# A change to a kernel

A Trainium2 kernel in raw Bass. Each change is traced through the code before it is run; then its result is given, and at the end why.

## The inputs

The reference program's inputs, by name, type and shape:

~~~text
x: float32 [32, 64, 256]
cond_256: float32 [32, 64]
mask_SxS_bk1: bool [64, 64]
L0_cond_Wq: float32 [256, 256]
L0_cond_Wk: float32 [256, 256]
L0_cond_Wv: float32 [256, 256]
L0_cond_Wo: float32 [256, 256]
L0_cond_rms_scale: float32 [256]
L0_cond_Wc: float32 [512, 64]
L0_cond_bc: float32 [512]
L0_ffn_router_w: float32 [8, 256]
L0_ffn_w1: float32 [8, 1024, 256]
L0_ffn_b1: float32 [8, 1024]
L0_ffn_w2: float32 [8, 256, 1024]
L0_ffn_b2: float32 [8, 256]
L1_cond_rms_w: float32 [256]
L1_cond_wg_W: float32 [256, 8]
L1_cond_wg_b: float32 [8]
L1_cond_gg_W: float32 [64, 8]
L1_cond_gg_b: float32 [8]
L1_cond_W1: float32 [8, 256, 512]
L1_cond_b1: float32 [8, 512]
L1_cond_W2: float32 [8, 512, 512]
L1_cond_b2: float32 [8, 512]
L1_cond_W3: float32 [8, 512, 256]
L1_cond_b3: float32 [8, 256]
L1_ffn_norm_w: float32 [256]
L1_ffn_wq: float32 [256, 2048]
L1_ffn_keys: float32 [8, 64, 2, 128]
L1_ffn_expert_down: float32 [4096, 256]
L1_ffn_expert_up: float32 [4096, 256]
~~~

## The kernel

This version passes the check below. Parts that the changes do not touch are left out, as marked.

~~~python
from contextlib import ExitStack
import numpy as np
import concourse.bass as bass
from concourse import mybir
F32 = mybir.dt.float32
BF16 = mybir.dt.bfloat16
U32 = mybir.dt.uint32
I32 = mybir.dt.int32
U8 = mybir.dt.uint8
ALU = mybir.AluOpType
ACT = mybir.ActivationFunctionType
AX = mybir.AxisListType
P = 128
BATCH, SEQ, D = 32, 64, 256
TOK = BATCH * SEQ
NT = TOK // P
KD = D // P
HEADS, DH = 16, 16
COND = 64
NE, TOPK = 8, 2
F0 = 1024
M1 = 512
GT = TOPK * NT + NE - 1
PH, PKEYS, PDK = 8, 64, 128
PE_N = PKEYS * PKEYS
BIG = 1e30
ROUND = 1.5 * 2 ** 23
REG = 4096
NA = 4
NG = TOK // 512
NC, G2, SUB = PE_N // P, 2 * P, 16
GROUPS = TOK // G2
SPLIT = 4
PART = PE_N // SPLIT
BLOCKS = [(0, 1, 16), (1, 1, 8), (2, 2, 5), (4, 4, 3), (8, 8, 1)]
FIRST = [0] * 17
# ... lines 37 to 39 left out
NCAND = FIRST[16]
class Own:
    def __init__(self, sem):
        self.sem, self.n = sem, 0
    def up(self):
        self.n += 1
        return self.sem, 1
class Space:
    pass
def bcast(a, names, shape, /, **sizes):
    return a.rearrange(names, **sizes).to_broadcast(shape)
def memory(nc, root):
    m = Space()
    def sb(name, shape, dt=F32):
        return root.enter_context(nc.sbuf_tensor(name, shape, dt))
    m.banks = root.enter_context(nc.psum_tensor("banks", [P, 8, 512], F32))
# ... lines 56 to 81 left out
    m.rows_in = nc.dram_tensor("rows_in", [TOK, D], F32, kind="Internal").ap()
    m.rows_out = nc.dram_tensor("rows_out", [GT * P, D], F32, kind="Internal").ap()
# ... lines 84 to 102 left out
    m.before = sb("before", [P, NT, NE])
# ... lines 104 to 120 left out
    def carver(at):
        def carve(*shape):
            nonlocal at
            n = int(np.prod(shape))
            piece, at = m.weights[:, at:at + n], at + n
            if len(shape) == 1:
                return piece
            names = " ".join(f"d{j}" for j in range(len(shape)))
            return piece.rearrange(f"p ({names}) -> p {names}", **{f"d{j}": shape[j] for j in range(len(shape))})
        return carve
# ... lines 131 to 154 left out
    carve = carver(0)
    m.hid = carve(NC, G2)
    m.hidf = m.hid.rearrange("p c t -> p (c t)")
    m.wqp = m.hidf[:, 0:4096].rearrange("p (g n) -> p g n", g=2 * PH)
    m.keyp = m.hidf[:, 4096:5120].rearrange("p (g n) -> p g n", g=2 * PH)
    m.mixb2 = [m.hidf[:, 5120 + n * D:5120 + (n + 1) * D] for n in range(8)]
    m.downT = carve(KD, PE_N)
    m.up = carve(NC, D)
    m.wkey = carve(KD, 2 * PH * PKEYS)
    m.xnT = carve(KD, TOK)
    m.iotax = carve(P * SUB // 2).bitcast(BF16).rearrange("p (a t) -> p a t", t=SUB)
    attf = m.att[:, :, :].rearrange("p n d -> p (n d)")
    m.lo, m.hi, m.hw = [], [], []
    for n in range(2):
        o = n * 2048
        m.lo.append(attf[:, o:o + 1024].bitcast(BF16).rearrange("p (a t) -> p a t", t=SUB))
        m.hi.append(attf[:, o + 1024:o + 1280].bitcast(BF16).rearrange("p (a t) -> p a t", t=SUB))
        m.hw.append(attf[:, o + 1280:o + 2048].bitcast(BF16).rearrange("p (m a t) -> p m a t", m=3, t=SUB))
    m.sims, m.rest = [m.ht[0][:, :], m.tokens4[:, :]], m.ht[1][:, :]
    s0, s1 = m.hs[0][:, :], m.hs[1][:, :]
# ... lines 175 to 177 left out
    m.j16 = s0[:, 640:768].bitcast(U32)
    m.packs = s1[:, 0:384]
    m.di = s1[:, 384:512].bitcast(BF16).rearrange("p (s m h) -> p s m h", s=2, m=16)
    m.key_f = s1[:, 512:768]
    m.i1h = s1[:, 768:832].bitcast(BF16)
    m.i2h = s1[:, 832:896].bitcast(BF16)
    m.q_h = s1[:, 896:960].bitcast(BF16)
    m.cand = m.ybias_f[:, 0:432].rearrange("p (h j) -> p h j", h=PH)
    m.cand2 = m.ybias_f[:, 432:864].rearrange("p (h j) -> p h j", h=PH)
    lk = m.ybias_f[:, 864:2048].bitcast(BF16)
    edges = [m.thr[:, :, :].rearrange("p e m -> p (e m)").bitcast(BF16), m.xg[1][:, P * 3 // 2:D].bitcast(BF16)]
    m.ta, m.tm, m.td = (a.rearrange("p (m h) -> p m h", h=PH) for a in (edges[0][:, 0:P], edges[0][:, P:2 * P], edges[1]))
    m.cmp = carve(16 * P // 2).bitcast(BF16).rearrange("p (m n) -> p m n", m=16)
    m.prod = lk[:, 0:2048].rearrange("p (m n) -> p m n", m=16)
    m.prod2 = m.rest.bitcast(BF16).rearrange("p (m n) -> p m n", m=16)
    m.jh = lk[:, 2048:2176]
    m.bh = lk[:, 2176:2304]
    m.turn = [m.xg[0][:, n * P:(n + 1) * P].bitcast(BF16).rearrange("p (a n) -> p a n", a=2) for n in range(2)]
    m.wpart = [m.xg[1 + n][:, 0:P * 3 // 2].bitcast(BF16).rearrange("p (a n) -> p a n", a=3) for n in range(2)]
    m.wres = m.rest[:, 512:768].rearrange("p (a n) -> p a n", a=2)
    m.sum8 = m.ybias_f[:, 0:512].bitcast(BF16).rearrange("p (m n) -> p m n", m=8)
    return m
SEMAPHORES = """
dve_own act_own pool_own
consts hmask_ready vbd_zero iotax_ready
ld_wq ld_wkvo ld_xt0 ld_xt1 ld_mask ld_x ld_small ld_w0 ld_w1 ld_rows ld_bias ld_keys ld_down ld_up
qk_proj qk_copied kbd_made v_proj v_copied scored masked nmx_ready exps_done rsum_read probs_ready
turned_p pts_copied weighed ots_copied out_proj att_kept squared
ssq_scaled sqrt_done ones_set cond_wide mod_done att_modulated att_turned xnt_copied logits_done
score_ready summed counted placed rows_ready inverse_summed slots_ready tiles_ready inverse_ready gate_diff gate_exp gate_ready
ld_xg0 ld_xg1 ld_xg2 st_ys0 st_ys1
x_turned xgt_copied h_done h_copied_dve h_copied_act h_turned bcol_ready h_gelu y_done ys_ready
ld_mix0 ld_mix1 ld_mix2 ld_mix3 ld_mix4 ld_mix5 ld_mix6 ld_mix7 mixed
wgr_ready cond_gate x1_turned smx_ready gate_soft
xb_turned xbt_copied h1_done h1_copied h1_turned h1_relu h2_done h2_copied h2_turned h2_relu y1_done ys1_ready bcol1_ready
wkey_done wkey_copied scaled_n n_turned xn_ready
sims_done sims_copied sims_taken packs_ready packs_turned w_copied turn_copied rest_taken kept hot_ready g_done weighed_hid
hid_done gelu_done out0_done out1_done out_added ld_store
""".split()
def semaphores(nc, root):
    return {n: root.enter_context(nc.semaphore(n)) for n in SEMAPHORES}
def constants_pool(e, m, s, own):
    e.memset(m.ident[:, :], 0.0).then_inc(*own.up())
    e.wait_ge(own.sem, own.n)
    e.affine_select(out=m.ident[:, :], in_=m.ident[:, :], compare_op=ALU.not_equal,
                    fill=1.0, base=0, pattern=[[-1, P]], channel_multiplier=1)
    e.memset(m.ones[:, :], 1.0).then_inc(*own.up())
    e.wait_ge(own.sem, own.n)
    e.affine_select(out=m.lower[:, :], in_=m.ones[:, :], compare_op=ALU.is_gt,
                    fill=0.0, base=0, pattern=[[1, P]], channel_multiplier=-1)
    e.iota(m.iota16[:, :, :], [[0, NE], [P, 16]], base=0, channel_multiplier=0, allow_small_or_imprecise_dtypes=True)
    e.iota(m.iotap[:, :], [[1, P]], base=0, channel_multiplier=0, allow_small_or_imprecise_dtypes=True)
    e.iota(m.token_t[:, :], [[P, NT]], base=0, channel_multiplier=0, allow_small_or_imprecise_dtypes=True)
    e.iota(m.token_p[:, :], [[0, 1]], base=0, channel_multiplier=1, allow_small_or_imprecise_dtypes=True)
    e.iota(m.iota8[:, :, :], [[0, NT], [1, NE]], base=0, channel_multiplier=0, allow_small_or_imprecise_dtypes=True)
    e.iota(m.iotag[:, :, :], [[1, GT], [0, NE]], base=0, channel_multiplier=0,
           allow_small_or_imprecise_dtypes=True).then_inc(s["consts"], 1)
    e.memset(m.hmask[:, :, :], 1.0).then_inc(*own.up())
    e.wait_ge(own.sem, own.n)
    e.affine_select(out=m.hmask[:, :, 0], in_=m.hmask[:, :, 0], compare_op=ALU.is_ge, fill=0.0,
                    base=0, pattern=[[-DH, 8]], channel_multiplier=1).then_inc(*own.up())
    e.wait_ge(own.sem, own.n)
    e.affine_select(out=m.hmask[:, :, 0], in_=m.hmask[:, :, 0], compare_op=ALU.is_ge, fill=0.0,
                    base=DH - 1, pattern=[[DH, 8]], channel_multiplier=-1).then_inc(s["hmask_ready"], 1)
    for vs in m.vbd:
        for v in vs:
            e.memset(v, 0.0).then_inc(s["vbd_zero"], 1)
def load_l0(e, m, s, io, x):
    w = m.weights[:, x * REG:(x + 1) * REG]
    e.dma_start(w[:, 0:2048].rearrange("p (c f) -> p c f", c=KD),
                io["w1T"][x].rearrange("(c p) f -> p c f", p=P)).then_inc(s["ld_w0"], 16)
    e.dma_start(w[:, 2048:4096].rearrange("p (c f) -> p c f", c=F0 // P),
                io["w2T"][x].rearrange("(c p) f -> p c f", p=P)).then_inc(s["ld_w0"], 16)
def load_l1(e, m, s, io, x):
    w = m.weights[:, x * REG:(x + 1) * REG]
    e.dma_start(w[:, 0:1024].rearrange("p (c f) -> p c f", c=KD),
                io["W1"][x].rearrange("(c p) f -> p c f", p=P)).then_inc(s["ld_w1"], 16)
    e.dma_start(w[:, 1024:3072].rearrange("p (c f) -> p c f", c=M1 // P),
                io["W2"][x].rearrange("(c p) f -> p c f", p=P)).then_inc(s["ld_w1"], 16)
    e.dma_start(w[:, 3072:4096].rearrange("p (c f) -> p c f", c=M1 // P),
                io["W3"][x].rearrange("(c p) f -> p c f", p=P)).then_inc(s["ld_w1"], 16)
def loads_sp(e, m, s, io):
# ... lines 260 to 270 left out
    for dst, src in ((m.rw[:, :, :], rows(io["routerT"])), (m.wgw[:, :, :], rows(io["wg_W"])),
# ... lines 272 to 274 left out
                     (m.gg1[COND:COND + 1, :], io["gg_b"]), (m.gg1[COND + 1:COND + 2, :], io["wg_b"]),
                     (m.ybias[:, :, :], bcast(io["b2"], "(a e) d -> a e d", [P, NE, D], a=1)),
                     (m.modw[0:COND, :], io["wcT"]), (m.modw[COND:COND + 1, :], io["bc"]),
                     (m.rsbc[:, :], io["rms_scale"].to_broadcast([P, D]))):
# ... lines 279 to 283 left out
B_S, B_T, B_O, B_W = 0, 2, 5, 6
PROJ = (4, 7)
def attention_sp(e, m, s, io):
    for g in range(2, NG):
        e.wait_ge(s["v_proj"], 2 * (4 * (g - 2) + 3) + 2)
        e.dma_start(m.xt[g % 2][:, :, :], io["xT"][:, g * 512:(g + 1) * 512].rearrange("(c p) t -> p c t", p=P)
                    ).then_inc(s[f"ld_xt{g % 2}"], 16)
def attention_pe(e, m, s):
    banks, ident = m.banks, m.ident
    taken, turn = [None, None], 0
    def projection_bank(sem, value):
        nonlocal turn
        turn += 1
        before, taken[turn % 2] = taken[turn % 2], (s[sem], value)
        if before:
            e.wait_ge(*before)
        return PROJ[turn % 2]
    def queries_keys(g, part):
        w, c = (m.wq, m.wk)[part // KD], part % KD
        b = projection_bank("qk_copied", 4 * g + part + 1)
        if part == 0:
            if g == 0:
                e.wait_ge(s["ld_wq"], 16)
            e.wait_ge(s[f"ld_xt{g % 2}"], 16 * (g // 2 + 1))
        if g == 0 and part == KD:
            e.wait_ge(s["ld_wkvo"], 48)
        for k in range(KD):
            i = e.matmul(banks[:, b, :], w[:, k, c * P:(c + 1) * P], m.xt[g % 2][:, k, :], start=(k == 0), stop=(k == KD - 1))
        i.then_inc(s["qk_proj"], 1)
    def values(i):
        xg, tl = m.xt[(i // 4) % 2], (i % 4) * P
        for bb in range(2):
            t0 = tl + bb * SEQ
            vb = projection_bank("v_copied", 2 * i + bb + 1)
            for par in range(2):
                for k in range(KD):
                    q = e.matmul(banks[par * SEQ:(par + 1) * SEQ, vb, 0:P], xg[:, k, t0:t0 + SEQ],
                                 m.wv[:, k, par * P:(par + 1) * P], start=(k == 0), stop=(k == KD - 1))
            q.then_inc(s["v_proj"], 1)
    def scores(i):
        g, tl = i // 4, (i % 4) * P
        e.wait_ge(s["kbd_made"], i + 1)
        if i > 0:
            e.wait_ge(s["masked"], i)
        for bb in range(2):
            for c in range(KD):
                q = e.matmul(banks[bb * SEQ:(bb + 1) * SEQ, B_S + c, :], m.qt[g % 2][:, c, tl + bb * SEQ:tl + (bb + 1) * SEQ],
                             m.kbd[bb][:, c, :, :].rearrange("p h t -> p (h t)"), start=True, stop=True)
        q.then_inc(s["scored"], 1)
    def turned_probabilities(i):
        e.wait_ge(s["probs_ready"], i + 1)
        if i > 0:
            e.wait_ge(s["pts_copied"], i)
        for hp in range(8):
            q = e.transpose(banks[:, B_T + hp // 4, (hp % 4) * P:(hp % 4 + 1) * P],
                            m.prb[i % 2][:, 2 * hp:2 * hp + 2, :].rearrange("p h t -> p (h t)"), ident[:, :])
        q.then_inc(s["turned_p"], 1)
    def weigh_values(i):
        e.wait_ge(s["pts_copied"], i + 1)
        e.wait_ge(s["v_copied"], 2 * i + 2)
        if i > 0:
            e.wait_ge(s["ots_copied"], i)
        for bb in range(2):
            for hp in range(8):
                r, c = 32 * (hp % 4), (hp // 4) * P
                q = e.matmul(banks[r:r + 32, B_O, c + bb * SEQ:c + (bb + 1) * SEQ], m.vbd[i % 3][bb][:, hp, :],
                             m.pts[:, hp, bb * SEQ:(bb + 1) * SEQ], start=True, stop=True, tile_position=(0, r))
        q.then_inc(s["weighed"], 1)
    def output(i):
        e.wait_ge(s["ots_copied"], i + 1)
        if i > 0:
            e.wait_ge(s["att_kept"], i)
        for c in range(KD):
            q = e.matmul(banks[:, B_W, 0:D], m.ots[:, c, :], m.wo[:, c, :], start=(c == 0), stop=(c == KD - 1))
        q.then_inc(s["out_proj"], 1)
# ... lines 359 to 379 left out
def attention_dve(e, m, s, own):
    banks = m.banks
    e.wait_ge(s["ld_mask"], 32)
    e.tensor_scalar(m.mneg[:, 0, :], m.mask8, -BIG, None, ALU.mult)
    e.tensor_scalar(m.scm[0][:, 0, :], m.mask8, -1.0, 1.0, ALU.mult, ALU.add).then_inc(*own.up())
    e.wait_ge(own.sem, own.n)
    e.tensor_reduce(m.valid[:, 0:1], m.scm[0][:, 0, :], AX.X, ALU.max).then_inc(*own.up())
    e.wait_ge(own.sem, own.n)
    e.reciprocal(m.valid[:, 1:2], m.valid[:, 0:1]).then_inc(*own.up())
    e.wait_ge(own.sem, own.n)
    e.tensor_tensor(m.valid[:, 2:3], m.valid[:, 0:1], m.valid[:, 1:2], ALU.mult).then_inc(*own.up())
    e.wait_ge(own.sem, own.n)
    e.wait_ge(s["hmask_ready"], 1)
    def keys(i):
        g, tl = i // 4, (i % 4) * P
        e.wait_ge(s["qk_copied"], 4 * g + 4)
        if i > 0:
            e.wait_ge(s["scored"], i)
        for bb in range(2):
            t0 = tl + bb * SEQ
            for c in range(KD):
                q = e.tensor_tensor(m.kbd[bb][:, c, :, :], m.kt[g % 2][:, c:c + 1, t0:t0 + SEQ].to_broadcast([P, 8, SEQ]),
                                    m.hmask[:, :, :].to_broadcast([P, 8, SEQ]), ALU.mult)
        q.then_inc(s["kbd_made"], 1)
# ... lines 404 to 417 left out
    value_turn, turn = {}, 4
# ... lines 419 to 430 left out
    def exponents(i):
        n = i % 2
        e.wait_ge(s["scored"], i + 1)
        if i > 1:
            e.wait_ge(s["exps_done"], i - 1)
        e.tensor_tensor(m.scm[n], banks[:, B_S:B_S + 2, :].rearrange("p a (h t) -> p (a h) t", h=8),
                        m.mneg[:, :, :].to_broadcast([P, HEADS, SEQ]), ALU.add).then_inc(s["masked"], 1)
        e.wait_ge(s["masked"], i + 1)
        e.tensor_reduce(m.mx[:, n, :], m.scm[n], AX.X, ALU.max).then_inc(*own.up())
        e.wait_ge(own.sem, own.n)
        e.tensor_scalar(m.nmx[:, n, :], m.mx[:, n, :], -(DH ** -0.5), None, ALU.mult).then_inc(s["nmx_ready"], 1)
    def take_weighed(i):
        e.wait_ge(s["weighed"], i + 1)
        if i > 0:
            e.wait_ge(s["out_proj"], i)
        e.tensor_copy(m.ots.rearrange("p c t -> p (c t)"), banks[:, B_O, 0:2 * P]).then_inc(s["ots_copied"], 1)
    def normalise(i):
        n = i % 2
        e.wait_ge(s["exps_done"], i + 1)
        e.reciprocal(m.rinv[:, n, :], m.rsum[:, n, :]).then_inc(s["rsum_read"], 1)
        e.wait_ge(s["rsum_read"], i + 1)
        e.tensor_scalar(m.rinv[:, n, :], m.rinv[:, n, :], m.valid[:, 2:3], None, ALU.mult).then_inc(*own.up())
        e.wait_ge(own.sem, own.n)
        e.tensor_tensor(m.prb[n], m.prb[n], bcast(m.rinv[:, n, :], "p (h o) -> p h o", [P, HEADS, SEQ], o=1),
                        ALU.mult).then_inc(s["probs_ready"], 1)
    def keep_output(i):
        e.wait_ge(s["out_proj"], i + 1)
        e.tensor_copy(m.att[:, i, :], banks[:, B_W, 0:D]).then_inc(s["att_kept"], 1)
# ... lines 459 to 476 left out
def attention_act(e, m, s, own):
    banks = m.banks
    turn = 0
    def take_projection(g, part):
        dst, c = (m.qt, m.kt)[part // KD], part % KD
        e.wait_ge(s["qk_proj"], 4 * g + part + 1)
        if g >= 2 and part == 0:
            e.wait_ge(s["scored"], 4 * (g - 2) + 4)
        e.copy(dst[g % 2][:, c, :], banks[:, PROJ[turn % 2], :]).then_inc(s["qk_copied"], 1)
    def exponentials(i):
        n = i % 2
        e.wait_ge(s["nmx_ready"], i + 1)
        if i > 1:
            e.wait_ge(s["turned_p"], i - 1)
            e.wait_ge(s["rsum_read"], i - 1)
        for h in range(HEADS):
            q = e.activation(m.prb[n][:, h, :], m.scm[n][:, h, :], ACT.Exp, bias=m.nmx[:, n, h:h + 1],
                             scale=DH ** -0.5, accum_out=m.rsum[:, n, h:h + 1])
        q.then_inc(s["exps_done"], 1)
    def take_turned(i):
        e.wait_ge(s["turned_p"], i + 1)
        if i > 0:
            e.wait_ge(s["weighed"], i)
        e.copy(m.pts[:, 0:4, :].rearrange("p h t -> p (h t)"), banks[:, B_T, :])
        e.copy(m.pts[:, 4:8, :].rearrange("p h t -> p (h t)"), banks[:, B_T + 1, :]).then_inc(s["pts_copied"], 1)
    def square(i):
        e.wait_ge(s["att_kept"], i + 1)
        if i > 0:
            e.wait_ge(s["squared"], i)
        e.activation(m.sqj, m.att[:, i, :], ACT.Square, accum_out=m.ssq[:, i:i + 1]).then_inc(s["squared"], 1)
# ... lines 507 to 526 left out
def scale_sums_dve(e, s, dst, src, eps, own):
    e.tensor_scalar(dst, src, 1.0 / D, eps, ALU.mult, ALU.add).then_inc(s["ssq_scaled"], 1)
def root_act(e, s, dst, n):
    e.wait_ge(s["ssq_scaled"], n)
    e.activation(dst, dst, ACT.Sqrt).then_inc(s["sqrt_done"], 1)
def invert_dve(e, s, dst, n, own):
    e.wait_ge(s["sqrt_done"], n)
    e.reciprocal(dst, dst).then_inc(*own.up())
    e.wait_ge(own.sem, own.n)
def modulation_pe(e, m, s, smalls):
    banks = m.banks
    def modulate(i):
        n = i % 2
        e.wait_ge(s["cond_wide"], i + 1)
        if i == 0:
            e.wait_ge(s["ld_small"], smalls)
        if i > 1:
            e.wait_ge(s["att_modulated"], i - 1)
        e.matmul(banks[:, n, :], m.condx[0:COND + 1, n, :], m.modw[:, :], start=True, stop=True).then_inc(s["mod_done"], 1)
    def logits(i):
        e.wait_ge(s["xnt_copied"], i + 1)
        for c in range(KD):
            q = e.matmul(banks[:, 4, i * NE:(i + 1) * NE], m.xnt[:, i % 2, c, :], m.rw[:, c, :], start=(c == 0), stop=(c == KD - 1))
        q.then_inc(s["logits_done"], 1)
# ... lines 551 to 567 left out
def modulation_dve(e, m, s, own):
# ... lines 569 to 576 left out
    for i in range(NT):
        n = i % 2
        e.wait_ge(s["mod_done"], i + 1)
        e.scalar_tensor_tensor(m.gmod[:, n, :], banks[:, n, D:2 * D], 1.0, m.rsbc[:, :], ALU.add, ALU.mult).then_inc(*own.up())
        e.wait_ge(own.sem, own.n)
        e.scalar_tensor_tensor(m.att[:, i, :], m.att[:, i, :], m.rms[:, i:i + 1], m.gmod[:, n, :],
                               ALU.mult, ALU.mult).then_inc(*own.up())
        e.wait_ge(own.sem, own.n)
        e.tensor_tensor(m.att[:, i, :], m.att[:, i, :], banks[:, n, 0:D], ALU.add).then_inc(s["att_modulated"], 1)
    e.wait_ge(s["logits_done"], NT)
    e.tensor_copy(m.logit[:, :, :].rearrange("p a b -> p (a b)"), banks[:, 4, 0:NT * NE]).then_inc(s["score_ready"], 1)
def modulation_act(e, m, s, own):
    def widen(i):
        n = i % 2
        if i > 1:
            e.wait_ge(s["mod_done"], i - 1)
        e.copy(m.condx[0:COND + 1, n, :].rearrange("p (b s) -> p b s", b=2),
               bcast(m.silu1[:, 2 * i:2 * i + 2], "p (b s) -> p b s", [COND + 1, 2, SEQ], s=1)).then_inc(s["cond_wide"], 1)
    root_act(e, s, m.rms[:, :], 1)
    e.wait_ge(s["ld_small"], 15 * 16)
# ... lines 597 to 609 left out
def store_rows_sp(e, m, s, src, ready, n0):
    for i in range(0, NT, 4):
        e.wait_ge(s[ready], n0 + i + 4)
        e.dma_start(m.rows_in[i * P:(i + 4) * P, :].rearrange("(n p) d -> p n d", p=P), src[:, i:i + 4, :]).then_inc(s["ld_rows"], 16)
def route_dve(e, m, s, r, own):
# ... lines 615 to 657 left out
    e.scalar_tensor_tensor(m.sums[:, :, :], bcast(m.base_e[:, :], "p (o a) -> p o a", [P, NT, NE], o=1), float(P),
                           banks[:, 4, 0:NT * NE].rearrange("p (n k) -> p n k", k=NE), ALU.mult, ALU.add).then_inc(*own.up())
    placed = own.n
    e.wait_ge(own.sem, tiles_past)
# ... lines 662 to 673 left out
    e.tensor_copy(m.slots[:, :, :], m.slot_f[:, :, :]).then_inc(s["slots_ready"], 1)
    e.tensor_scalar(m.slot_t[:, :, :], m.slot_f[:, :, :], 1.0 / P, 0.5 / P - 0.5, ALU.mult, ALU.add).then_inc(*own.up())
    e.wait_ge(own.sem, own.n)
    e.tensor_scalar(m.slot_t[:, :, :], m.slot_t[:, :, :], ROUND, None, ALU.add).then_inc(*own.up())
    e.wait_ge(own.sem, own.n)
    e.tensor_scalar(m.slot_t[:, :, :], m.slot_t[:, :, :], -ROUND, None, ALU.add).then_inc(*own.up())
    e.wait_ge(own.sem, own.n)
    e.scalar_tensor_tensor(m.slot_r[:, :, :], m.slot_t[:, :, :], -float(P), m.slot_f[:, :, :], ALU.mult, ALU.add).then_inc(*own.up())
    e.wait_ge(own.sem, own.n)
    by_tile = lambda a: bcast(a, "p (i o) -> p i o", [P, NT, GT], o=1)
    for k in range(TOPK):
        rows, tiles = m.rows_hot[k], m.tiles_hot[k]
        e.tensor_tensor(tiles[:, 0, :, :], bcast(m.iotag[:, :, 0], "p (o j) -> p o j", [P, NT, GT], o=1),
                        by_tile(m.slot_t[:, k, :]), ALU.is_equal).then_inc(*own.up())
        e.tensor_tensor(rows, bcast(m.iotap[:, :], "p (o j) -> p o j", [P, NT, P], o=1),
                        bcast(m.slot_r[:, k, :], "p (i o) -> p i o", [P, NT, P], o=1), ALU.is_equal)
        e.wait_ge(own.sem, own.n)
        e.tensor_scalar(tiles[:, 1, :, :], tiles[:, 0, :, :], m.token_p[:, 0:1], None, ALU.mult)
        e.tensor_tensor(tiles[:, 2, :, :], tiles[:, 0, :, :], by_tile(m.token_t[:, :]), ALU.mult).then_inc(s["rows_ready"], 1)
    e.wait_ge(s["inverse_summed"], r + 1)
    e.tensor_copy(m.inverse[:, :], banks[:, 6, 0:GT]).then_inc(s["inverse_ready"], 1)
# ... lines 695 to 708 left out
def expert_of(e, m, j):
    return e.value_load(m.tile_e[0:1, j:j + 1], min_val=0, max_val=NE - 1)
def fetch_pool(e, m, s, j, taken, r):
    n = j % 3
    if j >= 3:
        e.wait_ge(s[taken], j - 2)
    e.indirect_dma_start(m.xg[n][:, :], None, m.rows_in[:, :], bass.IndirectOffsetOnAxis(ap=m.inverse[:, j:j + 1], axis=0)
                         ).then_inc(s[f"ld_xg{n}"], 16)
XG_LOADS = [len(range(n, GT, 3)) for n in range(3)]
YS_STORES = [len(range(n, GT, 2)) for n in range(2)]
B_X, B_H, B_T2, B_Y = 0, 1, 3, 5
def experts0_pool(e, m, s):
    e.wait_ge(s["ld_rows"], 16 * 4)
    e.wait_ge(s["inverse_ready"], 1)
    for j in range(GT):
        fetch_pool(e, m, s, j, "x_turned", 0)
def experts0_pe(e, m, s):
    banks = m.banks
    def inputs(j):
        e.wait_ge(s[f"ld_xg{j % 3}"], 16 * (j // 3 + 1))
        if j > 0:
            e.wait_ge(s["xgt_copied"], j)
        for c in range(KD):
            q = e.transpose(banks[:, B_X, c * P:(c + 1) * P], m.xg[j % 3][:, c * P:(c + 1) * P], m.ident[:, :])
        q.then_inc(s["x_turned"], 1)
    def outputs(j, x):
        by = B_Y + j % 2
        e.wait_ge(s["h_gelu"], j + 1)
        if j > 1:
            e.wait_ge(s["ys_ready"], j - 1)
        for c in range(F0 // P):
            q = e.matmul(banks[:, by, 0:D], m.ht[j % 2][:, c * P:(c + 1) * P], m.weights[:, bass.ds(x * REG + 2048 + c * D, D)],
                         start=(c == 0), stop=(c == F0 // P - 1))
        q.then_inc(s["y_done"], 1)
# ... lines 743 to 746 left out
    before = None
# ... lines 748 to 770 left out
        before = x
# ... lines 772 to 774 left out
    def inputs(j):
        e.wait_ge(s["x_turned"], j + 1)
        if j > 1:
            e.wait_ge(s["h_done"], j - 1)
        e.tensor_copy(m.xnt[:, j % 2, :, :].rearrange("p c t -> p (c t)"), banks[:, B_X, 0:D]).then_inc(s["xgt_copied"], 1)
    def outputs(j):
        x = expert_of(e, m, j)
        e.wait_ge(s["y_done"], j + 1)
        if j > 1:
            e.wait_ge(s[f"st_ys{j % 2}"], 16 * (j // 2))
        e.tensor_tensor(m.ys[j % 2][:, :], banks[:, B_Y + j % 2, 0:D], m.ybias_f[:, bass.ds(x * D, D)], ALU.add).then_inc(s["ys_ready"], 1)
# ... lines 786 to 818 left out
def store_ys_sp(e, m, s, j, ready):
    e.wait_ge(s[ready], j + 1)
    e.dma_start(m.rows_out[j * P:(j + 1) * P, :], m.ys[j % 2][:, :]).then_inc(s[f"st_ys{j % 2}"], 16)
def experts0_sp(e, m, s, io):
    for j in range(1, GT + 1):
        store_ys_sp(e, m, s, j - 1, "ys_ready")
        if j % NT == 0:
            e.wait_ge(s["y_done"], j)
            load_l1(e, m, s, io, j // NT - 1)
def mix_pool(e, m, s, bufs, r):
    for n in range(2):
        e.wait_ge(s[f"st_ys{n}"], 16 * YS_STORES[n] * (r + 1))
    for i in range(NT):
        for k in range(TOPK):
            n = (i * TOPK + k) % 8
            if i >= 4:
                e.wait_ge(s["mixed"], NT * r + i - 3)
            e.indirect_dma_start(bufs[n], None, m.rows_out[:, :], bass.IndirectOffsetOnAxis(ap=m.slots[:, k, i:i + 1], axis=0)
                                 ).then_inc(s[f"ld_mix{n}"], 16)
def mix_landed(e, s, i, k, r):
    n = (i * TOPK + k) % 8
    e.wait_ge(s[f"ld_mix{n}"], 16 * (4 * r + i // 4 + 1))
def gates0_dve(e, m, s, own):
    e.tensor_tensor(m.slot_f[:, 0, :], m.top8[:, :, 1], m.top8[:, :, 0], ALU.subtract).then_inc(s["gate_diff"], 1)
    e.wait_ge(s["gate_exp"], 1)
    e.tensor_scalar(m.slot_f[:, 0, :], m.slot_f[:, 1, :], 1.0, None, ALU.add).then_inc(*own.up())
    e.wait_ge(own.sem, own.n)
    e.reciprocal(m.gate[:, :, 0], m.slot_f[:, 0, :]).then_inc(*own.up())
    e.wait_ge(own.sem, own.n)
    e.tensor_tensor(m.gate[:, :, 1], m.gate[:, :, 0], m.slot_f[:, 1, :], ALU.mult).then_inc(*own.up())
def gates0_act(e, m, s):
    e.wait_ge(s["gate_diff"], 1)
    e.activation(m.slot_f[:, 1, :], m.slot_f[:, 0, :], ACT.Exp).then_inc(s["gate_exp"], 1)
# ... lines 852 to 865 left out
def mix0_sp(e, m, s, io):
    n = GT // NT
    for i in range(2, NT, 4):
        mix_landed(e, s, i, 1, 0)
        load_l1(e, m, s, io, n)
        n += 1
    store_rows_sp(e, m, s, m.x_sb, "mixed", 0)
    for x in range(n, NE):
        load_l1(e, m, s, io, x)
    e.wait_ge(s["ys_ready"], GT)
    e.dma_start(m.ybias[:, :, :], bcast(io["m3"], "(a e) d -> a e d", [P, NE, D], a=1)).then_inc(s["ld_bias"], 16)
def gating_pe(e, m, s):
    banks = m.banks
    def logits(i):
        e.wait_ge(s["xnt_copied"], NT + i + 1)
        if i == 0:
            e.wait_ge(s["wgr_ready"], 1)
        for c in range(KD):
            q = e.matmul(banks[:, 4, i * NE:(i + 1) * NE], m.xnt[:, i % 2, c, :], m.wgr[:, c, :], start=(c == 0), stop=(c == KD - 1))
        q.then_inc(s["logits_done"], 1)
# ... lines 886 to 900 left out
def gating_act(e, m, s):
    for n in range(2):
        e.wait_ge(s[f"st_ys{n}"], 16 * YS_STORES[n])
    for i in range(NT):
# ... lines 905 to 911 left out
        e.copy(m.condx[:, n, :].rearrange("p (b s) -> p b s", b=2),
               bcast(m.cond1[:, 2 * i:2 * i + 2], "p (b s) -> p b s", [COND + 2, 2, SEQ], s=1)).then_inc(s["cond_gate"], 1)
        e.wait_ge(s["x1_turned"], i + 1)
        if i > 1:
# ... lines 916 to 920 left out
def gating_dve(e, m, s, own):
# ... lines 922 to 927 left out
    e.wait_ge(s["logits_done"], 2 * NT)
    e.tensor_tensor(score[:, :, :], by8(4), rows8(m.rms[:, :]), ALU.mult).then_inc(*own.up())
    e.wait_ge(own.sem, own.n)
    e.wait_ge(s["gate_soft"], NT)
# ... lines 932 to 940 left out
    e.wait_ge(own.sem, own.n)
    e.tensor_tensor(score[:, :, :], score[:, :, :], rows8(m.smx[:, :]), ALU.mult).then_inc(s["score_ready"], 1)
A_X, A_H1, A_H2, A_T1, A_T2, A_Y = 0, 1, 2, 3, 4, 5
def experts1_pool(e, m, s):
    e.wait_ge(s["ld_rows"], 2 * 16 * 4)
    e.wait_ge(s["inverse_ready"], 2)
    for j in range(GT):
        fetch_pool(e, m, s, j, "xb_turned", 1)
# ... lines 949 to 951 left out
    def inputs(j):
        n = j % 3
        e.wait_ge(s[f"ld_xg{n}"], 16 * (XG_LOADS[n] + j // 3 + 1))
        if j > 0:
            e.wait_ge(s["xbt_copied"], j)
        for c in range(KD):
            q = e.transpose(banks[:, A_X, c * P:(c + 1) * P], m.xg[n][:, c * P:(c + 1) * P], m.ident[:, :])
        q.then_inc(s["xb_turned"], 1)
    def hidden(j, bank, src, chunks, offset, done):
        for c in range(chunks):
            q = e.matmul(banks[:, bank, :], src(c), m.weights[:, bass.ds(x[j] * REG + offset + c * M1, M1)],
                         start=(c == 0), stop=(c == chunks - 1))
        q.then_inc(s[done], 1)
    def turned(bank, src, done):
        for c in range(M1 // P):
            q = e.transpose(banks[:, bank, c * P:(c + 1) * P], src[:, c * P:(c + 1) * P], m.ident[:, :])
        q.then_inc(s[done], 1)
# ... lines 969 to 1007 left out
    def inputs(j):
        e.wait_ge(s["xb_turned"], j + 1)
        if j > 1:
            e.wait_ge(s["h1_done"], j - 1)
        e.tensor_copy(m.xnt[:, j % 2, :, :].rearrange("p c t -> p (c t)"), banks[:, A_X, 0:D]).then_inc(s["xbt_copied"], 1)
# ... lines 1013 to 1064 left out
def experts1_sp(e, m, s, io):
    for j in range(GT):
        if j == 2 * NT - 1:
            e.wait_ge(s["y1_done"], 2 * NT)
            e.dma_start(m.wqp, io["wqp"]).then_inc(s["ld_keys"], 16)
            e.dma_start(m.keyp, io["keysT"]).then_inc(s["ld_keys"], 16)
        store_ys_sp(e, m, s, j, "ys1_ready")
B_SIM, B_HID, B_G, B_OUT, B_TR = 0, 1, 3, 5, 7
NQ, NS = NC // 2, P // SUB
EARLY = [6] * (GROUPS - 1) + [NQ]
TURN_AFTER = [3] + [12] * (GROUPS - 1)
AHEAD = (3, 5, 7, 9)
WEIGHTS_AT = (3, 5, 7, 8, 9, 10, 11, 12)
def norms_pe(e, m, s):
# ... lines 1079 to 1092 left out
    for i in range(NT):
# ... lines 1094 to 1099 left out
        for c in range(KD):
            q = e.transpose(banks[:, 4 + i % 2, c * P:(c + 1) * P], m.att[:, i, c * P:(c + 1) * P], m.ident[:, :])
        q.then_inc(s["n_turned"], 1)
def norms_act(e, m, s):
    for c in range(KD):
# ... lines 1105 to 1109 left out
    def group(q):
        root_act(e, s, m.rms[:, 4 * q:4 * q + 4], 3 + q)
        for i in range(4 * q, 4 * q + 4):
            e.wait_ge(s["n_turned"], i + 1)
            for c in range(KD):
                x = e.activation(m.xnT[:, c, i * P:(i + 1) * P], m.banks[:, 4 + i % 2, c * P:(c + 1) * P],
                                 ACT.Copy, scale=m.normw[:, c:c + 1])
            x.then_inc(s["xn_ready"], 1)
# ... lines 1118 to 1128 left out
def norms_dve(e, m, s, own, selection):
    e.tensor_copy(m.gate[:, :, :], m.top8[:, :, 0:TOPK])
    def edges():
        e.wait_ge(s["y1_done"], GT)
        for k in range(16):
            e.memset(m.ta[:, k, :], float(FIRST[k]))
            e.memset(m.tm[:, k, :], float(k))
            e.memset(m.td[:, k, :], float(FIRST[k] - FIRST[k - 1]) if k else 0.0).then_inc(*own.up())
        e.wait_ge(own.sem, own.n)
    def group(q):
        e.wait_ge(s["squared"], 2 * NT + 4 * q + 4)
        scale_sums_dve(e, s, m.rms[:, 4 * q:4 * q + 4], m.ssq[:, 4 * q:4 * q + 4], 1e-5, own)
        invert_dve(e, s, m.rms[:, 4 * q:4 * q + 4], 3 + q, own)
        for i in range(4 * q, 4 * q + 4):
            e.tensor_scalar(m.att[:, i, :], m.att[:, i, :], m.rms[:, i:i + 1], None, ALU.mult).then_inc(s["scaled_n"], 1)
    edges()
    for i in range(NT):
        mix_landed(e, s, i, 0, 1)
        e.tensor_scalar(m.att[:, i, :], m.mixb2[(2 * i) % 8], m.gate[:, i, 0:1], None, ALU.mult).then_inc(*own.up())
        e.wait_ge(own.sem, own.n)
        mix_landed(e, s, i, 1, 1)
# ... lines 1150 to 1157 left out
def norms_sp(e, m, s, io):
    for c, i in enumerate(WEIGHTS_AT):
        e.wait_ge(s["mixed"], NT + i + 1)
        o = c % SPLIT * PART
        if c < SPLIT:
            e.dma_start(m.downT[:, :, o:o + PART], io["downT"][:, o:o + PART].rearrange("(k p) n -> p k n", p=P)
                        ).then_inc(s["ld_down"], 16)
        else:
            e.dma_start(m.up[:, o // P:(o + PART) // P, :], io["up"][o:o + PART, :].rearrange("(c p) n -> p c n", p=P)
                        ).then_inc(s["ld_up"], 16)
def iotax_pool(e, m, s):
    e.wait_ge(s["y1_done"], GT)
    e.iota(m.iotax, [[1, P], [0, SUB]], base=0, channel_multiplier=0, allow_small_or_imprecise_dtypes=True).then_inc(s["iotax_ready"], 1)
def similar_pe(e, m, s, i, half):
    k = 2 * i + half
    if k == 0:
        e.wait_ge(s["wkey_copied"], 4)
    else:
        e.wait_ge(s["sims_copied"], k)
    e.wait_ge(s["xn_ready"], i + 1)
    for c in range(KD):
        q = e.matmul(m.banks[:, B_SIM, :], m.xnT[:, c, i * P:(i + 1) * P], m.wkey[:, c, half * 512:(half + 1) * 512],
                     start=(c == 0), stop=(c == KD - 1))
    q.then_inc(s["sims_done"], 1)
def similar_act(e, m, s, i, half):
    e.wait_ge(s["sims_done"], 2 * i + half + 1)
    if i > 1:
        e.wait_ge(s["sims_taken"], i - 1)
    e.copy(m.sims[i % 2][:, half * 512:(half + 1) * 512], m.banks[:, B_SIM, :]).then_inc(s["sims_copied"], 1)
def select_dve(e, m, s, own, i):
    def top16(vals, idxs, src, spare):
# ... lines 1189 to 1212 left out
        return own.n
    e.wait_ge(s["sims_copied"], 2 * i + 2)
    picked = yield from top16(lambda g: m.top[:, g * 16:(g + 1) * 16], lambda g: m.topi[:, g * 16:(g + 1) * 16],
                              m.sims[i % 2].rearrange("p (g k) -> p g k", k=PKEYS), m.rest.rearrange("p (g k) -> p g k", k=PKEYS))
# ... lines 1217 to 1224 left out
    paired = own.n
    e.tensor_copy(m.key_f, m.topi).then_inc(s["sims_taken"], 1)
    e.wait_ge(s["sims_taken"], i + 1)
    kf = m.key_f.rearrange("p (h s m) -> p s m h", h=PH, s=2)
    for half in range(2):
# ... lines 1230 to 1238 left out
    if i > 0:
        e.wait_ge(s["packs_turned"], i)
    e.tensor_scalar(m.packs[:, 0:P].rearrange("p (r h) -> p r h", h=PH), turned(m.w16), 0.0, None, ALU.max)
    by_rank = lambda a: a.rearrange("p m (r h) -> p m r h", h=PH)
    every_rank = lambda a: bcast(a, "p m (o h) -> p m o h", [P, 16, 16, PH], o=1)
    def compare(position, edge):
        e.tensor_tensor(by_rank(m.cmp), bcast(position, "p (o r h) -> p o r h", [P, 16, 16, PH], o=1, h=PH),
                        every_rank(edge), ALU.is_ge).then_inc(*own.up())
    def products(dst, steps):
        e.tensor_tensor(by_rank(dst), by_rank(m.cmp), every_rank(steps), ALU.mult).then_inc(*own.up())
        return own.n
    def halve(src, dst, w, ready):
        e.wait_ge(own.sem, ready)
        if w > 1:
            e.tensor_tensor(dst[:, 0:w, :], src[:, 0:2 * w:2, :], src[:, 1:2 * w:2, :], ALU.add).then_inc(*own.up())
        else:
            e.tensor_tensor(dst, src[:, 0, :], src[:, 1, :], ALU.add).then_inc(*own.up())
        return own.n
# ... lines 1257 to 1284 left out
    e.wait_ge(own.sem, b)
    e.scalar_tensor_tensor(m.packs[:, 2 * P:3 * P], m.q_h, float(PKEYS), m.i2h, ALU.mult, ALU.add).then_inc(s["packs_ready"], 1)
def rest_parts_dve(e, m, s, own, i):
    wpart = m.wpart[i % 2]
    e.wait_ge(s["turn_copied"], i + 1)
    e.tensor_tensor(m.wres[:, 0, :], m.banks[:, B_TR, 0:P], wpart[:, 0, :], ALU.subtract).then_inc(s["rest_taken"], 1)
    yield
    e.wait_ge(s["rest_taken"], i + 1)
    e.tensor_copy(wpart[:, 1, :], m.wres[:, 0, :]).then_inc(*own.up())
    made = own.n
    yield
    e.wait_ge(own.sem, made)
    e.tensor_tensor(m.wres[:, 1, :], m.wres[:, 0, :], wpart[:, 1, :], ALU.subtract).then_inc(*own.up())
    made = own.n
    yield
    e.wait_ge(own.sem, made)
    e.tensor_copy(wpart[:, 2, :], m.wres[:, 1, :]).then_inc(s["kept"], 1)
def alternate(main, fill):
    for kind in main:
        if kind == "chain":
            next(fill, None)
def keyed_pe(e, m, s):
    banks = m.banks
    def outputs(g, n, q):
        if q == 0:
            e.wait_ge(s["ld_up"], 16 * SPLIT)
            e.wait_ge(s["weighed_hid"], NS * (2 * g + n + 1))
            if g > 0:
                e.wait_ge(s["out_added"], 2 * (g - 1) + n + 1)
        for c in (2 * q, 2 * q + 1):
            x = e.matmul(banks[:, B_OUT + n, 0:D], m.hid[:, c, n * P:(n + 1) * P], m.up[:, c, :],
                         start=(c == 0), stop=(c == NC - 1))
        x.then_inc(s[f"out{n}_done"], 1)
    def burst(g, qs):
        for q in qs:
            if g > 0:
                for n in range(2):
                    if n or q >= EARLY[g - 1]:
                        outputs(g - 1, n, q)
            if g < GROUPS:
                k, b = NQ * g + q, B_HID + q % 2
                if k == 0:
                    e.wait_ge(s["ld_down"], 16 * SPLIT)
                    e.wait_ge(s["wkey_copied"], 4)
                    e.wait_ge(s["xn_ready"], NT)
                if k > 1:
                    e.wait_ge(s["gelu_done"], k - 1)
                for h in range(2):
                    for c in range(KD):
                        x = e.matmul(banks[:, b, h * G2:(h + 1) * G2], m.downT[:, c, (2 * q + h) * P:(2 * q + h + 1) * P],
                                     m.xnT[:, c, g * G2:(g + 1) * G2], start=(c == 0), stop=(c == KD - 1))
                x.then_inc(s["hid_done"], 1)
    def turn_over(i):
        e.wait_ge(s["packs_ready"], i + 1)
        if i > 0:
            e.wait_ge(s["rest_taken"], i)
        for k in range(3):
            x = e.transpose(banks[:, B_TR, k * P:(k + 1) * P], m.packs[:, k * P:(k + 1) * P], m.ident[:, :])
        x.then_inc(s["packs_turned"], 1)
    def spread(i, k):
        n, step = k % 2, NS * i + k
        e.wait_ge(s["hot_ready"], step + 1)
        if step > 1:
            e.wait_ge(s["weighed_hid"], step - 1)
        for t in range(SUB):
            for part in range(3):
                x = e.matmul(banks[:, B_G + n, t * NC:(t + 1) * NC], m.lo[n][:, :, t], m.hw[n][:, part, :, t],
                             start=(part == 0), stop=(part == 2))
        x.then_inc(s["g_done"], 1)
    for g in range(GROUPS):
        i0, i1 = 2 * g, 2 * g + 1
        burst(g, range(TURN_AFTER[g]))
        turn_over(i0)
        burst(g, range(TURN_AFTER[g], NQ))
        turn_over(i1)
        out_q = 0
        for step in range(2 * NS):
            spread(i0 + step // NS, step % NS)
            if step in AHEAD and g + 1 < GROUPS:
                similar_pe(e, m, s, i0 + 2 + AHEAD.index(step) // 2, AHEAD.index(step) % 2)
            if step > NS:
                upto_q = EARLY[g] * (step - NS) // (NS - 1)
                for q in range(out_q, upto_q):
                    outputs(g, 0, q)
                out_q = upto_q
    burst(GROUPS, range(NQ))
def keyed_act(e, m, s):
    banks = m.banks
    def gelus(g, qs):
        for q in qs:
            k = NQ * g + q
            e.wait_ge(s["hid_done"], k + 1)
            if g > 0:
                for n in range(2):
                    e.wait_ge(s[f"out{n}_done"], NQ * (g - 1) + q + 1)
            elif q == 0:
                e.wait_ge(s["mixed"], 2 * NT)
            e.activation(m.hid[:, 2 * q:2 * q + 2, :].rearrange("p c t -> p (c t)"), banks[:, B_HID + q % 2, :], ACT.Gelu
                         ).then_inc(s["gelu_done"], 1)
    def turn_over(i):
        e.wait_ge(s["packs_turned"], i + 1)
        if i > 1:
            e.wait_ge(s["weighed_hid"], NS * (i // 2 * 2))
        e.copy(m.wpart[i % 2][:, 0, :], banks[:, B_TR, 0:P])
        e.copy(m.turn[i % 2].rearrange("p a n -> p (a n)"), banks[:, B_TR, P:3 * P]).then_inc(s["turn_copied"], 1)
    for g in range(GROUPS):
        i0 = 2 * g
        gelus(g, range(TURN_AFTER[g]))
        turn_over(i0)
        gelus(g, range(TURN_AFTER[g], NQ))
        turn_over(i0 + 1)
        if g + 1 < GROUPS:
            for half in range(4):
                similar_act(e, m, s, i0 + 2 + half // 2, half % 2)
def keyed_dve(e, m, s, own, selection):
    banks = m.banks
    def spread(i, k):
        n, step = k % 2, NS * i + k
        cols = slice(k * SUB, (k + 1) * SUB)
        one = lambda a, w: bcast(a, "p (o t) -> p o t", [P, w, SUB], o=1)
        e.wait_ge(s["kept"], i + 1)
        if step == 0:
            e.wait_ge(s["iotax_ready"], 1)
            e.wait_ge(s["n_turned"], NT)
        elif step > 1:
            e.wait_ge(s["g_done"], step - 1)
        e.tensor_tensor(m.hi[n], m.iotax[:, 0:NC, :], one(m.turn[i % 2][:, 0, cols], NC), ALU.is_equal).then_inc(*own.up())
        e.tensor_tensor(m.lo[n], m.iotax, one(m.turn[i % 2][:, 1, cols], P), ALU.is_equal)
        e.wait_ge(own.sem, own.n)
        e.tensor_tensor(m.hw[n], bcast(m.hi[n], "p (o a) t -> p o a t", [P, 3, NC, SUB], o=1),
                        bcast(m.wpart[i % 2][:, :, cols], "p m (o t) -> p m o t", [P, 3, NC, SUB], o=1), ALU.mult
                        ).then_inc(s["hot_ready"], 1)
    def weigh(i, k):
        t0 = (i % 2) * P + k * SUB
        e.wait_ge(s["g_done"], NS * i + k + 1)
        e.wait_ge(s["gelu_done"], NQ * (i // 2 + 1))
        e.tensor_tensor(m.hid[:, :, t0:t0 + SUB], m.hid[:, :, t0:t0 + SUB],
                        banks[:, B_G + k % 2, :].rearrange("p (t c) -> p c t", c=NC), ALU.mult).then_inc(s["weighed_hid"], 1)
    def add_out(i):
        e.wait_ge(s[f"out{i % 2}_done"], NQ * (i // 2 + 1))
        e.tensor_tensor(m.x_sb[:, i, :], m.x_sb[:, i, :], banks[:, B_OUT + i % 2, 0:D], ALU.add).then_inc(s["out_added"], 1)
    for g in range(GROUPS):
        i0, i1 = 2 * g, 2 * g + 1
        selection1 = select_dve(e, m, s, own, i1)
        alternate(selection if g == 0 else select_dve(e, m, s, own, i0), selection1)
        rest0 = rest_parts_dve(e, m, s, own, i0)
        alternate(selection1, rest0)
        alternate(rest0, iter(()))
        before = None
        for step in range(2 * NS):
            i, k = (i0, i1)[step // NS], step % NS
            spread(i, k)
            if step == 2:
                rest1 = rest_parts_dve(e, m, s, own, i1)
                if g > 0:
                    for n in range(2):
                        next(rest1)
                        add_out(i0 - 2 + n)
                alternate(rest1, iter(()))
            if before:
                weigh(*before)
            before = (i, k)
        weigh(*before)
    add_out(NT - 2)
    add_out(NT - 1)
def keyed_sp(e, m, s, out):
    for i in range(NT):
        e.wait_ge(s["out_added"], i + 1)
        e.dma_start(out[i * P:(i + 1) * P, :], m.x_sb[:, i, :]).then_inc(s["ld_store"], 16)
    e.wait_ge(s["ld_store"], 16 * NT)
def build(nc, io, out):
    with ExitStack() as root:
        m, s = memory(nc, root), semaphores(nc, root)
        dve, act, pool = Own(s["dve_own"]), Own(s["act_own"]), Own(s["pool_own"])
        smalls = loads_sp(nc.sync, m, s, io)
        def pool_program(e):
            constants_pool(e, m, s, pool)
            experts0_pool(e, m, s)
            mix_pool(e, m, s, m.mixb, 0)
            experts1_pool(e, m, s)
            mix_pool(e, m, s, m.mixb2, 1)
            iotax_pool(e, m, s)
        def sp_program(e):
            attention_sp(e, m, s, io)
            store_rows_sp(e, m, s, m.att, "att_modulated", 0)
            e.wait_ge(s["logits_done"], NT)
            for x in range(NE - NA, NE):
                load_l0(e, m, s, io, x)
            experts0_sp(e, m, s, io)
            mix0_sp(e, m, s, io)
            experts1_sp(e, m, s, io)
            norms_sp(e, m, s, io)
            keyed_sp(e, m, s, out)
        def pe_program(e):
            attention_pe(e, m, s)
            modulation_pe(e, m, s, smalls)
            route_pe(e, m, s, 0)
            experts0_pe(e, m, s)
            gating_pe(e, m, s)
            route_pe(e, m, s, 1)
            experts1_pe(e, m, s)
            norms_pe(e, m, s)
            keyed_pe(e, m, s)
        def dve_program(e):
            attention_dve(e, m, s, dve)
            modulation_dve(e, m, s, dve)
            route_dve(e, m, s, 0, dve)
            gates0_dve(e, m, s, dve)
            experts0_dve(e, m, s, dve)
            mix0_dve(e, m, s, dve)
            gating_dve(e, m, s, dve)
            route_dve(e, m, s, 1, dve)
            experts1_dve(e, m, s, dve)
            selection = select_dve(e, m, s, dve, 0)
            norms_dve(e, m, s, dve, selection)
            keyed_dve(e, m, s, dve, selection)
        def act_program(e):
            attention_act(e, m, s, act)
            modulation_act(e, m, s, act)
            gates0_act(e, m, s)
            experts0_act(e, m, s)
            gating_act(e, m, s)
            experts1_act(e, m, s)
            norms_act(e, m, s)
            keyed_act(e, m, s)
        pool_program(nc.gpsimd)
        sp_program(nc.sync)
        pe_program(nc.tensor)
        dve_program(nc.vector)
        act_program(nc.scalar)
def layout(i):
    A = {k: np.asarray(v) for k, v in i.items()}
    x = A["x"].reshape(TOK, D)
    def cols(b):
        return b.reshape(NE, -1, P).transpose(2, 0, 1)
    order = np.arange(PE_N).reshape(2, PKEYS // 2, PKEYS).transpose(1, 0, 2).reshape(-1)
    wv = A["L0_cond_Wv"].T.reshape(D, HEADS // 2, 2, DH)
    d = dict(
# ... lines 1523 to 1525 left out
        rms_scale=A["L0_cond_rms_scale"].reshape(1, D), wcT=A["L0_cond_Wc"].T, bc=A["L0_cond_bc"].reshape(1, 2 * D),
        routerT=A["L0_ffn_router_w"].T, w1T=A["L0_ffn_w1"].transpose(0, 2, 1), b1=cols(A["L0_ffn_b1"]),
        w2T=A["L0_ffn_w2"].transpose(0, 2, 1), b2=A["L0_ffn_b2"],
        rms_w=A["L1_cond_rms_w"].reshape(KD, P).T, wg_W=A["L1_cond_wg_W"], wg_b=A["L1_cond_wg_b"].reshape(1, NE),
        gg_W=A["L1_cond_gg_W"], gg_b=A["L1_cond_gg_b"].reshape(1, NE),
        W1=A["L1_cond_W1"], m1=cols(A["L1_cond_b1"]), W2=A["L1_cond_W2"], m2=cols(A["L1_cond_b2"]),
        W3=A["L1_cond_W3"], m3=A["L1_cond_b3"], norm_w=A["L1_ffn_norm_w"].reshape(KD, P).T,
        wqp=A["L1_ffn_wq"].reshape(D, 2 * PH, PDK).transpose(2, 1, 0),
# ... lines 1534 to 1537 left out
def kernel(**inputs):
    from concourse import bacc
    from concourse.bass_utils import run_bass_kernel_spmd
    arrays = layout(inputs)
    nc = bacc.Bacc("TRN2", target_bir_lowering=False, num_devices=1)
    io = {n: nc.dram_tensor(f"in_{n}", a.shape, mybir.dt.from_np(a.dtype), kind="ExternalInput").ap()
          for n, a in arrays.items()}
    out = nc.dram_tensor("out_0", [TOK, D], F32, kind="ExternalOutput").ap()
    build(nc, io, out)
    r = run_bass_kernel_spmd(nc, [{f"in_{n}": a for n, a in arrays.items()}], core_ids=[0])
    return r.results[0]["out_0"].reshape(BATCH, SEQ, D)
~~~

## The check

Each version is built for the chip and then run in the instruction-level simulator with its race detector on. The run must end, and the outputs must be finite and agree with the reference within bounds. A version can fail by a data race, a semaphore race, a deadlock, NaN or inf, wrong values, a read of memory that it has not written, or a refusal by the build. The simulator fills memory that was never written with NaN and refuses most reads of bytes that still belong to an earlier tile.

## Change 1, to the kernel above

~~~diff
--- before.py
+++ after.py
@@ -211,7 +211,7 @@
 wgr_ready cond_gate x1_turned smx_ready gate_soft
 xb_turned xbt_copied h1_done h1_copied h1_turned h1_relu h2_done h2_copied h2_turned h2_relu y1_done ys1_ready bcol1_ready
 wkey_done wkey_copied scaled_n n_turned xn_ready
-sims_done sims_copied sims_taken packs_ready packs_turned w_copied turn_copied rest_taken kept hot_ready g_done weighed_hid
+sims_done sims_copied sims_taken packs_ready packs_turned w_copied turn_copied rest_taken kept hi_made hot_ready g_done weighed_hid
 hid_done gelu_done out0_done out1_done out_added ld_store
 """.split()
 def semaphores(nc, root):
@@ -1408,9 +1408,8 @@
             e.wait_ge(s["n_turned"], NT)
         elif step > 1:
             e.wait_ge(s["g_done"], step - 1)
-        e.tensor_tensor(m.hi[n], m.iotax[:, 0:NC, :], one(m.turn[i % 2][:, 0, cols], NC), ALU.is_equal).then_inc(*own.up())
         e.tensor_tensor(m.lo[n], m.iotax, one(m.turn[i % 2][:, 1, cols], P), ALU.is_equal)
-        e.wait_ge(own.sem, own.n)
+        e.wait_ge(s["hi_made"], step + 1)
         e.tensor_tensor(m.hw[n], bcast(m.hi[n], "p (o a) t -> p o a t", [P, 3, NC, SUB], o=1),
                         bcast(m.wpart[i % 2][:, :, cols], "p m (o t) -> p m o t", [P, 3, NC, SUB], o=1), ALU.mult
                         ).then_inc(s["hot_ready"], 1)
@@ -1452,6 +1451,16 @@
         e.wait_ge(s["out_added"], i + 1)
         e.dma_start(out[i * P:(i + 1) * P, :], m.x_sb[:, i, :]).then_inc(s["ld_store"], 16)
     e.wait_ge(s["ld_store"], 16 * NT)
+def keyed_pool(e, m, s):
+    e.wait_ge(s["iotax_ready"], 1)
+    e.wait_ge(s["n_turned"], NT)
+    for step in range(NS * NT):
+        i, cols = step // NS, slice(step % NS * SUB, (step % NS + 1) * SUB)
+        e.wait_ge(s["kept"], i + 1)
+        if step > 1:
+            e.wait_ge(s["hot_ready"], step - 1)
+        e.tensor_tensor(m.hi[step % 2], m.iotax[:, 0:NC, :], bcast(m.turn[i % 2][:, 0, cols], "p (o t) -> p o t", [P, NC, SUB], o=1),
+                        ALU.is_equal).then_inc(s["hi_made"], 1)
 def build(nc, io, out):
     with ExitStack() as root:
         m, s = memory(nc, root), semaphores(nc, root)
@@ -1464,6 +1473,7 @@
             experts1_pool(e, m, s)
             mix_pool(e, m, s, m.mixb2, 1)
             iotax_pool(e, m, s)
+            keyed_pool(e, m, s)
         def sp_program(e):
             attention_sp(e, m, s, io)
             store_rows_sp(e, m, s, m.att, "att_modulated", 0)
~~~

### Trace

1. The diff by hunk.
- Hunk 1 adds the semaphore name `hi_made`.
- Hunk 2, DVE `spread`: drops the `is_equal` that wrote `m.hi[n]` and its `own.up()`, and replaces the wait on `own.sem` by `e.wait_ge(s["hi_made"], step + 1)`.
- Hunk 3 adds `keyed_pool`: per step, GpSimd reads `m.iotax[:, 0:NC, :]` and a 16-column slice of `m.turn[i % 2][:, 0]`, writes `m.hi[step % 2]`, and increments `hi_made`.
- Hunk 4 calls `keyed_pool` after `iotax_pool`.

2. Semaphore count. The rows of `SEMAPHORES` before the change hold 3, 4, 14, 11, 7, 9, 12, 5, 10, 9, 5, 13, 5, 12 and 6 names, 125 in all. The new total is 126. The Trainium skill's overview gives 256 per core, so there is room. `hi_made` has a single incrementing engine, one queue, and counts to 128. Only DVE waits on it.

3. Trip counts. NT = 2048/128 = 16, NS = 128/16 = 8, GROUPS = 2048/256 = 8. Pool runs `range(NS * NT)`, which is 128 steps. DVE runs 8 groups of 16 steps, with `step = NS * i + k` inside `spread` going 0 to 127. Pool's `i = step // NS` and columns `step % NS * SUB` give the same tile and slice: step 0 is tile 0, columns 0:16; step 9 is tile 1, columns 16:32; step 127 is tile 15, columns 112:128. Buffer parity: DVE uses `n = k % 2`, Pool uses `step % 2`. NS = 8 is even, so `(8i + k) % 2 == k % 2`. They agree.

4. Is the new operation legal on its engine? The output is bf16 [128, 32, 16] in SBUF: `attf[:, o + 1024:o + 1280]` is 256 fp32 words, 512 bf16, which is 32 × 16. The first input is `iotax`, bf16 in the weights tensor, sliced to 32 of 128 rows. The second is bf16 in `m.xg[0]`, rearranged `"p (o t) -> p o t"` with o = 1 and broadcast to [128, 32, 16]. No operand is in PSUM, which GpSimd cannot reach. All start at partition 0 and have three dimensions. The `bcast` call passes its three positionals and `o=1` correctly. The GPSIMD page describes `tensor_tensor` there, each core on its own 16 partitions; the Trainium skill does not say which comparison ops that form accepts. No printed line speaks against `is_equal`. A little doubt about the build stays here.

5. RAW on `hi`. DVE at step 0 waits `hi_made` ≥ 1, which Pool's first instruction gives at completion; at step 9 it waits 10; at step 127 it waits 128. Pool's instruction for that step is exactly the one that supplies the count, and Pool's queue holds them in order. Could the Q7 cores run apart, so that `hi_made` counts early? The skill's GPSIMD page says that an instruction completes only when all eight cores have finished with their writes landed, so the increment covers all 128 partitions. A count of step + 1 needs step + 1 completions. Moreover Pool step `s + 2` waits on `hot_ready`, which bounds the overlap to two steps with different buffers.

6. WAR on `hi`. Pool at step 2 waits `hot_ready` ≥ 1: the `hw` product of step 0, the reader of `hi[0]`, is complete. At step 9 it waits 8, covering steps 0 to 7, and step 7 was the last reader of `hi[1]`. At step 127 it waits 126, covering step 125. PE's `spread` reads only `m.lo[n]` and `m.hw[n]`, never `hi`. This closes, and it orders Pool's WAW on the same buffer as well.

7. Is `turn` ready when Pool reads it? ACT writes it in `turn_over` with `turn_copied`. Pool does not wait on `turn_copied`, but on `kept` ≥ i + 1. `rest_parts_dve` begins with `e.wait_ge(s["turn_copied"], i + 1)`, then `rest_taken`, two waited `made` values, and last the instruction that increments `kept`. So `kept` = i + 1 follows the ACT copy of tile i. The ACT copy to `turn` carries `turn_copied` itself.

8. Does ACT overwrite `turn` too early now that Pool is the reader? For i = 2 ACT waits `weighed_hid` ≥ 8·2 = 16; for i = 3 also 16; for i = 14 it is 112. `weighed_hid` 16 comes from `weigh` of step 15, which waited `g_done` 16, which PE gives after `hot_ready` 16, whose instruction waited `hi_made` 16. Thus Pool's reads for tiles 0 and 1 are finished. The old ACT wait covers the new engine through that chain.

9. First write into the `att` alias. `hi[0]` covers `attf` 1024:1280 (tile 4) and `hi[1]` covers 3072:3328 (tile 12). PE reads `att` until `n_turned` reaches NT, and Pool waits for that. DVE's last in-place scaling is in `norms_dve`, ahead of `keyed_dve` in DVE's program, and Pool also waits `kept` ≥ 1, produced in `keyed_dve`. ACT's squares are waited for by `e.wait_ge(s["squared"], ...)` before the scaling. The printed waits suffice without the omitted part of `norms_pe`.

10. `iotax`. Pool writes it and waits `iotax_ready` ≥ 1 before reading. DVE keeps its own wait at step 0 for `lo`. Nothing printed rewrites it: `m.cmp` is carved after it, at later columns.

11. The removed self-wait. Did other DVE work lean on `e.wait_ge(own.sem, own.n)` in `spread`? `hw` now reads `hi` from Pool, and `wpart` under the `kept` wait, which is still first. `rest_parts_dve` keeps its captured `made` values, and `own.n` simply grows less, so no later wait asks for a missing count. `lo` never had an increment; it goes before `hw` in the strict FIFO of DVE, and PE waits on `hw`'s `hot_ready`, as before. For scratch reused by the next `select_dve`, the `kept` wait of tile i1 stands behind the earlier selection work. The left-out lines of `select_dve` and `top16` cannot be checked further.

12. Is there a cycle? Pool step 0 needs `kept` 1; DVE reaches that in `rest0` before any `hi_made` wait. Pool step 8 needs `kept` 2; DVE emits `rest1` at step 2, after `spread` for step 2 and before step 3. DVE's step 2 needs `hi_made` 3, which needs `kept` 1 and `hot_ready` 1, both earlier. `rest1` needs `turn_copied` 2, which depends on PE's `turn_over(i1)` and ACT's copy, neither of which needs Pool. Step 16 needs `kept` 3, from group 1's `rest0`, before DVE's step 16. ACT's copy of tile 2 needs `weighed_hid` 16, given at the end of group 0. The last Pool step needs `hot_ready` 126, from DVE step 125. Every demand looks backward.

13. Port sharing between DVE and GpSimd only blocks one until the other ends. The DVE hang condition needs inputs in different quadrants, and here all start at partition 0. Values are integers up to 31 and 127 in bf16, exact, so the comparison gives the same 0 and 1.

14. Weighing. The riskiest new access is Pool's read of `m.turn` against ACT's next overwrite; `e.wait_ge(s["weighed_hid"], NS * (i // 2 * 2))` closes it by way of `hot_ready` and `hi_made`. No ordering or counting fault was found. The residue is the acceptance of `is_equal` on GpSimd by the build. The forecast is that the version passes.

Verdict before the run: it passes the check (chance of passing: 88 in 100).

### Result

The version was refused by the build.

~~~text
AssertionError: tensor_tensor on nc.gpsimd: is_equal with in0 dt.bfloat16, in1 dt.bfloat16 and out dt.bfloat16 has no Pool-engine datapath: with a floating-point out the Pool engine runs only pow, or add, subtract and mult on floating-point inputs (neuron-cc: NCC_IBIR766 "the Pool engine only supports pow/add/subtract/mult for float TensorTensor", or NCC_IXCG966 / NCC_IXCG083 when in0 is a 32- or 64-bit integer); use nc.vector.tensor_tensor
  line 1556, in kernel: build(nc, io, out)
  line 1520, in build: pool_program(nc.gpsimd)
  line 1476, in pool_program: keyed_pool(e, m, s)
  line 1462, in keyed_pool: e.tensor_tensor(m.hi[step % 2], m.iotax[:, 0:NC, :], bcast(m.turn[i % 2][:, 0, cols], "p (o t) -> p o t", [P, NC, SUB], o=1),
~~~

## Trying a fix

The message refuses the `tensor_tensor` of `keyed_pool`: `is_equal` with `m.iotax`, `m.turn` and `m.hi` all bfloat16. With a floating-point output the Pool engine runs only pow, or add, subtract and mult on floating-point inputs. The `is_equal` line of `keyed_pool` sets the fault off, when `build` reaches `pool_program`, so nothing ran. The same comparison was accepted on DVE, and `keyed_pool` holds the only one printed on Pool. A repair that keeps this `tensor_tensor` on GpSimd has to give it an arithmetic operation and still give 0 and 1 to the product. GpSimd can subtract: its result is zero exactly where the two values are equal. DVE already reads `m.hi` for `m.hw`, so `scalar_tensor_tensor` can compare with 0.0 and multiply there, without another pass over `m.hi`.

~~~diff
--- before.py
+++ after.py
@@ -1411,7 +1411,8 @@
         e.tensor_tensor(m.lo[n], m.iotax, one(m.turn[i % 2][:, 1, cols], P), ALU.is_equal)
         e.wait_ge(s["hi_made"], step + 1)
-        e.tensor_tensor(m.hw[n], bcast(m.hi[n], "p (o a) t -> p o a t", [P, 3, NC, SUB], o=1),
-                        bcast(m.wpart[i % 2][:, :, cols], "p m (o t) -> p m o t", [P, 3, NC, SUB], o=1), ALU.mult
-                        ).then_inc(s["hot_ready"], 1)
+        for part in range(3):
+            q = e.scalar_tensor_tensor(m.hw[n][:, part, :, :], m.hi[n], 0.0, one(m.wpart[i % 2][:, part, cols], NC),
+                                       ALU.is_equal, ALU.mult)
+        q.then_inc(s["hot_ready"], 1)
     def weigh(i, k):
         t0 = (i % 2) * P + k * SUB
@@ -1461,5 +1462,5 @@
             e.wait_ge(s["hot_ready"], step - 1)
         e.tensor_tensor(m.hi[step % 2], m.iotax[:, 0:NC, :], bcast(m.turn[i % 2][:, 0, cols], "p (o t) -> p o t", [P, NC, SUB], o=1),
-                        ALU.is_equal).then_inc(s["hi_made"], 1)
+                        ALU.subtract).then_inc(s["hi_made"], 1)
 def build(nc, io, out):
     with ExitStack() as root:
~~~

Subtract on bf16 inputs is among the operations that the message allows. Differences of small integers are exact, so comparing with 0.0 restores the same factors, and the products keep their values. The product becomes three DVE instructions with two free dimensions each; only the last raises `hot_ready`, which DVE's order makes cover all three, so the counts stay at 128. The remaining risks are a build rule on `scalar_tensor_tensor` and an ordering fault that the refusal hid. Chance of passing: 85 in 100.

The patched version passed the check.

The run confirms that the build accepts `ALU.subtract` on Pool and the three `scalar_tensor_tensor` instructions, and that values and order hold in the simulator; the patched version was not run on a chip. The patch cures the fault and keeps Pool's step beside DVE's `lo` work. It gives up a part of the change: the comparison itself is DVE's again, inside the product, and `m.hi` now holds differences.

## Why change 1 failed

The rule that decides the case comes from the build's message: a `tensor_tensor` on Pool is judged by its ALU operation together with the dtypes of its inputs and output, and a floating-point output leaves out every comparison. Before the change the line was protected by its engine: it stood in the `spread` of `keyed_dve`, where the same operands and operation are accepted.

On a chip. The build refuses this version, so no program exists and nothing reaches a chip.

The trace in hindsight. Step 4 went wrong. It rested on "No printed line speaks against `is_equal`", treating the absence of a rule as permission. The operation, the engine and the dtype were all printed: `ALU.is_equal`, `pool_program(nc.gpsimd)`, and `.bitcast(BF16)` on `iotax`, `turn` and the `hi` list. In the kernel before the change every printed `is_equal` in `tensor_tensor` form stands in a DVE function, and the printed Pool code holds no `tensor_tensor` at all; that called for more than "a little doubt". Step 14 named the right residue but ranked it below an ordering risk already closed.

Step 2 holds: the string `SEMAPHORES` prints 15 rows with the sizes listed there, 125 names in all, and `hi_made` makes 126, well below 256. The failing version never ran, so its ordering was not tested as it stood. The patched version keeps the waits of steps 5 to 8, on `hi_made`, `hot_ready`, `kept` and `weighed_hid`, and the check passed with them.

To carry over. When an elementwise `tensor_tensor` moves from DVE to GpSimd, check its ALU operation together with the dtypes of its inputs and output: by the build's message a floating-point output allows only `pow`, or `add`, `subtract` and `mult` on floating-point inputs. So a `tensor_tensor` `is_equal` with a bf16 output must stay on DVE, though GpSimd may prepare it with a `subtract`.
